# A change to a kernel

A Trainium2 kernel in raw Bass. Each change is traced through the code before it is run; then its result is given, and at the end why.

## The inputs

From the reference program:

~~~python
kernel_name = 'mk_adj_seq_d4_adj_r2_a514d2'
~~~

The reference program's inputs, by name, type and shape:

~~~text
x: float32 [64, 128, 256]
adj: float32 [64, 128, 128]
L0_gnn_Wq: float32 [256, 256]
L0_gnn_bq: float32 [256]
L0_gnn_Wk: float32 [256, 256]
L0_gnn_bk: float32 [256]
L0_gnn_Wv: float32 [256, 256]
L0_gnn_bv: float32 [256]
L0_gnn_Wo: float32 [256, 256]
L0_gnn_bo: float32 [256]
L0_gnn_gamma: float32 [256]
L0_gnn_beta: float32 [256]
L1_gnn_fc_w: float32 [256, 256]
L1_gnn_fc_b: float32 [256]
L1_gnn_q_w: float32 [1, 256]
L1_gnn_q_b: float32 [1]
L1_gnn_k_w: float32 [1, 256]
L1_gnn_k_b: float32 [1]
L2_gnn_W_q: float32 [256, 256]
L2_gnn_b_q: float32 [256]
L2_gnn_W_k: float32 [256, 256]
L2_gnn_b_k: float32 [256]
L2_gnn_W_v: float32 [256, 256]
L2_gnn_b_v: float32 [256]
L2_gnn_w_g: float32 [512]
L2_gnn_b_g: float32 []
L3_gnn_W_fc: float32 [256, 256]
L3_gnn_b_fc: float32 [256]
L3_gnn_w_q: float32 [256, 1]
L3_gnn_b_q: float32 [1]
L3_gnn_w_k: float32 [256, 1]
L3_gnn_b_k: float32 [1]
~~~

## The kernel

This version passes the check below. Parts that the changes do not touch are left out, as marked.

~~~python
from contextlib import ExitStack
import concourse.bass as bass
from concourse import mybir
FP32 = mybir.dt.float32
FP32R = mybir.dt.float32r
BF16 = mybir.dt.bfloat16
ALU = mybir.AluOpType
ACT = mybir.ActivationFunctionType
AX = mybir.AxisListType
B, N, D, H = 64, 128, 256, 8
DK = D // H
P = 128
KT = D // P
HPT = P // DK
PAIRS = B // 2
PN = 2 * N
DV = DK + 1
DX = D + 2
# ... lines 19 to 23 left out
MASKED = 1e9
LEAKY = 0.01
W_SLOTS = ["q0", "k0", "v0", "o0", "fc1", "q2", "k2", "v2", "fc3"]
B_SLOTS = ["v0", "o0", "fc1", "v2", "fc3"]
def wait(eng, sem, value):
    if isinstance(value, int) and value <= 0:
        return
    eng.wait_ge(sem, value)
def steps(eng, first, last, even_first, even_end, emit):
    for t in range(first, even_first):
        emit(t, t % 2)
    with eng.Fori(even_first, even_end - 1, 2) as t:
        emit(t, 0)
        emit(t + 1, 1)
    for t in range(even_end, last + 1):
        emit(t, t % 2)
def within(t, lo, hi):
    return not isinstance(t, int) or lo <= t < hi
def build(nc, x, adj, weights, fc_rev, qk_w, bias_cols, bias_rows, qk_b, gamma, beta, w_g, b_g, eye, out):
    ctx = ExitStack()
    with ctx:
        def sb(name, shape, dt=FP32):
            return ctx.enter_context(nc.sbuf_tensor(name, shape, dt))
        def sem(name):
            return ctx.enter_context(nc.semaphore(name))
        X = sb("X", [P, B * D])
        ADJ = sb("ADJ", [P, B * N])
        w_hi = sb("w_hi", [P, len(W_SLOTS), KT, DX], FP32R)
        w_lo = sb("w_lo", [P, len(W_SLOTS), KT, DX], FP32R)
        ident = sb("ident", [P, P])
        bcol = sb("bcol", [P, 4, KT])
        brow = sb("brow", [96, len(B_SLOTS), DX], BF16)
        ones3 = sb("ones3", [96, P], BF16)
        gamma_b = sb("gamma_b", [P, D])
        beta_b = sb("beta_b", [P, D])
        xin = sb("xin", [P, 2, 2, D])
# ... lines 60 to 66 stand in the diff
        node_b = sb("node_b", [P, 2, 2, 2])
        log_adj = sb("log_adj", [P, 2, 2, N])
        edge_b = sb("edge_b", [P, 2, 2, N])
        att = sb("att", [P, 2, H, N])
        attT = sb("attT", [P, 2, H, N])
        rsum = sb("rsum", [P, 2, H])
        onorm = sb("onorm", [P, 2, D])
        oT_hi = sb("oT_hi", [P, KT, PN], FP32R)
        oT_lo = sb("oT_lo", [P, KT, PN], FP32R)
        yres = sb("yres", [P, 2, D])
        stats = sb("stats", [P, 2, 6])
        mv = sb("mv", [P, 2, 2])
        veps = sb("veps", [P, 2, 1])
        rstd = sb("rstd", [P, 2, 1])
# ... lines 81 to 95 stand in the diff
        XO, QK, VY, PV = bank
        load_x = [sem(f"load_x{c}") for c in range(CHUNKS)]
        load_adj = [sem(f"load_adj{c}") for c in range(CHUNKS)]
# ... lines 99 to 103 left out
        prepared = sem("prepared")
# ... lines 105 to 107 left out
        Xg = X[:, :].rearrange("p (g d) -> p g d", d=D)
        Ag = ADJ[:, :].rearrange("p (g n) -> p g n", n=N)
# ... lines 110 to 130 left out
        def slot(names, name):
            return names.index(name)
        FC = [slot(W_SLOTS, "fc1"), slot(W_SLOTS, "fc3")]
        WV2 = slot(W_SLOTS, "v2")
        FB = [slot(B_SLOTS, "fc1"), slot(B_SLOTS, "fc3")]
# ... lines 136 to 145 left out
        def scalar_prep(act):
            act.dma_start(ident[:, :], eye).then_inc(load_c, 16)
            act.dma_start(fc_raw, fc_rev).then_inc(load_c, 16)
            act.dma_start(qkw, qk_w).then_inc(load_c, 16)
            act.dma_start(bcol[:, :, :], bias_cols[:, 0:4, :]).then_inc(load_c, 16)
            act.dma_start(bfc, bias_cols[:, 4:6, :]).then_inc(load_c, 16)
            act.dma_start(row_raw[:, :, 0:D], bias_rows.partition_broadcast(96)).then_inc(load_c, 16)
            act.dma_start(qkb, qk_b.partition_broadcast(96)).then_inc(load_c, 16)
            act.dma_start(gamma_b[:, :], gamma.partition_broadcast(P)).then_inc(load_c, 16)
# ... lines 155 to 160 stand in the diff
            act.wait_ge(prepared, PREPARED)
            for c in range(LATE, CHUNKS):
# ... lines 163 to 169 stand in the diff
            nc.gpsimd.memset(ln_eps[:, :], LN_EPS).then_inc(prepared, 1)
            nc.gpsimd.memset(row_raw[:, :, D:DX], 0.0).then_inc(prep_p, 1)
            nc.gpsimd.memset(ones3[:, :], 0.0).then_inc(prep_p, 1)
            pool.wait_ge(prep_p, 2)
            for r in (0, 32, 64):
                nc.gpsimd.memset(ones3[r:r + 1, :], 1.0).then_inc(prepared, 1)
        def tensor_prep(pe):
            pe.wait_ge(load_c, 11 * 16)
            for f in range(2):
                for m in range(KT):
                    for t in range(KT):
                        mm = nc.tensor.matmul(PV[:, 4 * f + 2 * m:4 * f + 2 * m + 2],
                                              fc_raw[:, f, t, m * P:(m + 1) * P], qkw[:, f, t, :],
                                              start=(t == 0), stop=(t == KT - 1))
            mm.then_inc(prep_t, 1)
            for f in range(2):
                for t in range(KT):
                    mm = nc.tensor.matmul(VY[0:96, 2 * f:2 * f + 2],
                                          bfc[:, f, t:t + 1].broadcast_to([P, 96]), qkw[:, f, t, :],
                                          start=(t == 0), stop=(t == KT - 1))
            mm.then_inc(prep_t, 1)
        def vector_prep(dve):
            dve.wait_ge(load_w, 16)
            nc.vector.tensor_copy(w_hi[:, :, :, 0:D], w_raw).then_inc(prep_v, 1)
            dve.wait_ge(prep_v, 1)
            nc.vector.tensor_tensor(w_lo[:, :, :, 0:D], w_raw,
                                    w_hi[:, :, :, 0:D].bitcast(FP32), ALU.subtract).then_inc(prepared, 1)
# ... lines 197 to 231 left out
        PREPARED = 2 + 5 + 3 + 1 + 2 + 1 + 3
        def matmul3(o, l_hi, l_lo, r_hi, r_lo, start, stop):
            nc.tensor.matmul(o, l_hi, r_hi, start=start, stop=False)
            nc.tensor.matmul(o, l_lo, r_hi, start=False, stop=False)
            return nc.tensor.matmul(o, l_hi, r_lo, start=False, stop=stop)
        def projected(o, t, j, w, b, cols, par):
            nc.tensor.matmul(o, ones3[:, :], brow[:, b, 0:cols], start=True, stop=False)
            for k in range(KT):
                mm = matmul3(o, xT_hi[:, par, k, j * N:(j + 1) * N], xT_lo[:, par, k, j * N:(j + 1) * N],
                             w_hi[:, w, k, 0:cols], w_lo[:, w, k, 0:cols], False, k == KT - 1)
            return mm
# ... lines 243 to 257 left out
        def attention(layer):
            L = f"{layer}"
# ... lines 260 to 265 left out
            q_ready, q_done = sem("q_ready" + L), sem("q_done" + L)
            k_ready, k_done_a, k_done_v = sem("k_ready" + L), sem("k_done_a" + L), sem("k_done_v" + L)
            v_ready, v_done = sem("v_ready" + L), sem("v_done" + L)
            s_ready, max_done = sem("s_ready" + L), sem("max_done" + L)
            exp_half, mul_half = sem("exp_half" + L), sem("mul_half" + L)
            at_ready, at_done = sem("at_ready" + L), sem("at_done" + L)
            pv_ready, rec_done, norm_done = sem("pv_ready" + L), sem("rec_done" + L), sem("norm_done" + L)
            adj_ready = sem("adj_ready" + L)
            ot_ready, ot_hi, ot_lo = sem("ot_ready" + L), sem("ot_hi" + L), sem("ot_lo" + L)
            y_ready, res_done, st_done = sem("y_ready" + L), sem("res_done" + L), sem("st_done" + L)
            mv_done, ve_done, rstd_done = sem("mv_done" + L), sem("ve_done" + L), sem("rstd_done" + L)
            z_done = sem("z_done" + L)
            log_done, kb_ready, edge_done = sem("log_done" + L), sem("kb_ready" + L), sem("edge_done" + L)
            sum_done = sem("sum_done" + L)
            VB = [VY, XO]
            final = xfinal[layer]
            def start(eng):
                if layer:
                    eng.wait_ge(xfinal[layer - 1], B)
                else:
                    eng.wait_ge(prepared, PREPARED)
            progs["sync"].append(lambda sp: (start(sp), stage_x(sp, layer, staged, xt_ready)))
            def pool_step(t, par):
                for j in range(2):
                    g = 2 * t + j
                    wait(nc.gpsimd, mv_done, g + 1)
                    nc.gpsimd.tensor_tensor(veps[:, j, :], mv[:, j, 1:2], ln_eps[:, :], ALU.add)\
                        .then_inc(ve_done, 1)
                    wait(nc.gpsimd, ve_done, g + 1)
                    wait(nc.gpsimd, final, g - 1)
                    nc.gpsimd.tensor_tensor(rstd[:, j, :], veps[:, j, :], mhalf[:, :], ALU.pow)\
                        .then_inc(rstd_done, 1)
            def pool_prog(pool):
                if normed:
                    start(pool)
                    steps(pool, 0, PAIRS - 1, 2, PAIRS, pool_step)
            progs["gpsimd"].append(pool_prog)
            def transpose_x(pe, i, par):
# ... lines 304 to 310 stand in the diff
                    for j in range(2):
# ... lines 312 to 317 stand in the diff
                        mm = matmul3(o_bank[:, m * PN:(m + 1) * PN],
                                     w_hi[:, w, k, m * P:(m + 1) * P], w_lo[:, w, k, m * P:(m + 1) * P],
                                     xT_hi[:, par, k, :], xT_lo[:, par, k, :], k == 0, k == KT - 1)
                mm.then_inc(ready, 1)
            def scores(pe, g, j, par):
                if normed:
                    wait(pe, exp_half, 2 * g)
                else:
                    wait(pe, sum_done, g)
# ... lines 327 to 333 stand in the diff
                wait(pe, mul_half if normed else exp_half, 2 * g + 2)
                wait(pe, at_done, g)
                for h in range(H):
                    mm = nc.tensor.transpose(AT[:, h, :], att[:, j, h, :], ident[:, :])
                mm.then_inc(at_ready, 1)
            def values(pe, g, j, par):
                wait(pe, at_done, g + 1)
                wait(pe, norm_done, g)
                for h in range(H):
                    mm = nc.tensor.matmul(PV[:, h * DV:(h + 1) * DV], attT[:, j, h, :],
                                          V[:, par, j, h, :], start=True, stop=True)
                mm.then_inc(pv_ready, 1)
            def pe_step(t, par):
                pe = nc.tensor
                a, b, bp = 2 * (t - 1), 2 * (t - 1) + 1, 2 * (t - 1) - 1
# ... lines 349 to 354 stand in the diff
                    pe.wait_ge(k_done_v, t)
                    scores(pe, a, 0, 1 - par)
# ... lines 357 to 430 stand in the diff
                nc.scalar.copy(attT[:, j, :, :], AT[:, :, :]).then_inc(at_done, 1)
            def evac_x(act, i, par):
                act.wait_ge(xt_ready, i + 1)
                wait(act, k_ready, i - 1)
# ... lines 435 to 492 stand in the diff
                evac_x(act, 0, 0)
                steps(act, 0, PAIRS + 1, 4, PAIRS - 2, act_step)
            progs["scalar"].append(act_prog)
            def head_max(dve, g, j, epar):
                dve.wait_ge(s_ready, g + 1)
                wait(dve, exp_half, 2 * (g - 1))
                src = SC[:, :, :]
                if not normed:
                    dve.wait_ge(edge_done, g + 1)
                    wait(dve, at_ready, g - 1)
                    src = att[:, j, :, :]
                    nc.vector.tensor_tensor(src, SC[:, :, :],
                                            edge_b[:, epar, j, :].unsqueeze(1).broadcast_to([P, H, N]),
                                            ALU.add).then_inc(sum_done, 1)
                    dve.wait_ge(sum_done, g + 1)
                nc.vector.tensor_reduce(negmax[:, j, :], src, AX.X, ALU.max, negate=True)\
                    .then_inc(max_done, 1)
            def edge_bias(dve, t, par):
                dve.wait_ge(kb_ready, t + 1)
                dve.wait_ge(log_done, t + 1)
                wait(dve, sum_done, 2 * (t - 1))
                for j in range(2):
                    nc.vector.scalar_tensor_tensor(edge_b[:, par, j, :], VB[j][:, 3 * N:4 * N],
                                                   node_b[:, par, j, 0:1], log_adj[:, par, j, :],
                                                   ALU.add, ALU.add).then_inc(edge_done, 1)
            def clip_adj(dve, t, par):
                wait(dve, mul_half, 4 * (t - 1))
# ... lines 520 to 533 stand in the diff
                nc.vector.reciprocal(rsum[:, j, :], o[:, :, DK]).then_inc(rec_done, 1)
                dve.wait_ge(rec_done, g + 1)
            def finish_norm(dve, g, j, pair):
                norm(dve, g, j)
                o = PV[:, 0:H * DV].rearrange("p (h d) -> p h d", h=H)
                if normed:
                    wait(dve, ot_ready, pair)
                else:
                    wait(dve, final, g - 1)
                nc.vector.tensor_tensor(onorm[:, j, :].rearrange("p (h d) -> p h d", h=H), o[:, :, 0:DK],
                                        rsum[:, j, :].unsqueeze(2).broadcast_to([P, H, DK]),
                                        ALU.mult).then_inc(norm_done, 1)
                if not normed:
                    dve.wait_ge(norm_done, g + 1)
                    xg = X[:, bass.ds(g * D, D)]
                    nc.vector.tensor_tensor(xg, onorm[:, j, :], xg, ALU.add).then_inc(final, 1)
            def low_x(dve, i, par):
# ... lines 551 to 632 stand in the diff
            w = slot(W_SLOTS, "fc" + L)
            br = slot(B_SLOTS, "fc" + L)
            staged = [sem(f"staged{L}_{p}") for p in range(2)]
            xt_ready, xt_hi, xt_lo = sem("xt_ready" + L), sem("xt_hi" + L), sem("xt_lo" + L)
            v_ready, v_done = sem("v_ready" + L), sem("v_done" + L)
            kb_ready, logit_done, leaky_done = sem("kb_ready" + L), sem("logit_done" + L), sem("leaky_done" + L)
            max_done, exp_done, mask_ready = sem("max_done" + L), sem("exp_done" + L), sem("mask_ready" + L)
            pt_ready, pt_done, pv_ready, rec_done = (sem(n + L) for n in ("pt_ready", "pt_done", "pv_ready", "rec_done"))
            final = xfinal[layer]
            VB = [QK, VY]
            KB = SC[:, 0:2, :]
            PT = AT[:, 0:2, :]
# ... lines 645 to 647 left out
            def transpose_x(pe, i, par):
                pe.wait_ge(staged[par], 8 * (i - par) + 16)
                wait(pe, xt_lo, i)
                for k in range(KT):
                    for j in range(2):
                        mm = nc.tensor.transpose(XO[:, k * PN + j * N:k * PN + (j + 1) * N],
                                                 xin[:, par, j, k * P:(k + 1) * P], ident[:, :])
# ... lines 655 to 695 stand in the diff
                wait(act, v_ready, i - 1)
                nc.scalar.copy(xT_hi[:, par, :, :], XO[:, :].rearrange("p (k n) -> p k n", k=KT))\
                    .then_inc(xt_hi, 1)
            def act_step(t, par):
                act = nc.scalar
                if within(t, 0, PAIRS):
                    act.wait_ge(v_ready, t + 1)
                    wait(act, pv_ready, t - 1)
# ... lines 704 to 726 stand in the diff
                nc.vector.tensor_tensor(xT_lo[:, par, :, :], XO[:, :].rearrange("p (k n) -> p k n", k=KT),
# ... lines 728 to 769 stand in the diff
                sp.wait_ge(xfinal[3], 2 * i + 2)
                sp.dma_start(out[bass.ds(i * 2, 2)].rearrange("g p d -> p g d"),
                             X[:, bass.ds(i * 2 * D, 2 * D)].rearrange("p (g d) -> p g d", g=2))\
                    .then_inc(stored, 16)
            sp.wait_ge(stored, 16 * PAIRS)
# ... lines 775 to 785 left out
        def _(sp):
            for part in progs["sync"]:
                part(sp)
# ... lines 789 to 839 left out
~~~

## The check

Each version is built for the chip and then run in the instruction-level simulator with its race detector on. The run must end, and the outputs must be finite and agree with the reference within bounds. A version can fail by a data race, a semaphore race, a deadlock, NaN or inf, wrong values, a read of memory that it has not written, or a refusal by the build. The simulator fills memory that was never written with NaN and refuses most reads of bytes that still belong to an earlier tile. The race detector takes semaphore waits and drains, with what follows from them, as order. Queue order serves between TensorE's matmuls and transposes, except in the row-tile case below; on another engine it does not order a compute instruction's write after an earlier compute instruction's read, whatever the distance. It also counts as data races, when nothing orders them, two engines on one PSUM bank and 32-partition quadrant, reads included; two matmuls from different row tiles of one tiling mode into one bank and quadrant; and two Pool instructions in which different Q7 cores both read or both write the same 16 partitions, the cores being counted from each operand's start partition. A wait on an engine's compute instruction covers its earlier compute instructions. Most reads of SBUF or PSUM bytes last written under another tensor's name are refused, padding included.

## Change 1, to the kernel above

~~~diff
--- before.py
+++ after.py
@@ -60,7 +60,7 @@
         xT_hi = sb("xT_hi", [P, 2, KT, PN], FP32R)
         xT_lo = sb("xT_lo", [P, 2, KT, PN], FP32R)
         QT = sb("QT", [P, 2, KT, PN])
-        KBD = sb("KBD", [P, KT, 2, HPT, N])
+        KBD = sb("KBD", [P, 2, KT, 2, HPT, N])
         V = sb("V", [P, 2, 2, H, DV])
         negmax = sb("negmax", [P, 2, H])
         adjw = sb("adjw", [P, 2, 2, N])
@@ -81,15 +81,14 @@
         mhalf = sb("mhalf", [P, 1])
         eps_col = sb("eps_col", [P, 1])
         ln_eps = sb("ln_eps", [P, 1])
-        VX = sb("VX", [P, 2, 2, DX])
-        mbias = sb("mbias", [P, 2, N])
-        logit = sb("logit", [P, 2, N])
-        leaky = sb("leaky", [P, 2, N])
+        spare = att[:, :, :, :].rearrange("p a h n -> p (a h n)")
+        VX = spare[:, 0:4 * DX].rearrange("p (a j d) -> p a j d", a=2, j=2)
+        mbias, logit, leaky = (spare[:, 4 * DX + n * PN:4 * DX + (n + 1) * PN].rearrange("p (j n) -> p j n", j=2)
+                               for n in range(3))
+        prob, probT = attT[:, 0, 0:2, :], attT[:, 0, 2:4, :]
         nmax1 = sb("nmax1", [P, 2])
-        prob = sb("prob", [P, 2, N])
         psum1 = sb("psum1", [P, 2])
-        prec = sb("prec", [P, 2])
-        probT = sb("probT", [P, 2, N])
+        prec = sb("prec", [P, 2, 2])
         bank = [ctx.enter_context(nc.psum_tensor(f"bank{n}", [P, 512], FP32)) for n in range(4)]
         SC = ctx.enter_context(nc.psum_tensor("SC", [P, H, N], FP32))
         AT = ctx.enter_context(nc.psum_tensor("AT", [P, H, N], FP32))
@@ -155,6 +154,7 @@
             act.dma_start(beta_b[:, :], beta.partition_broadcast(P)).then_inc(load_c, 16)
             act.dma_start(wg_raw, w_g).then_inc(load_c, 16)
             act.dma_start(bg, b_g.partition_broadcast(96)).then_inc(load_c, 16)
+            nc.scalar.preload_act_table_set("natural_log_exp_and_others")
             act.wait_ge(load_c, 11 * 16)
             for s in (0, 2):
                 nc.scalar.mul(bcol[:, s, :], bcol[:, s, :], float(DK) ** -0.5).then_inc(prepared, 1)
@@ -163,7 +163,7 @@
                 act.dma_start(Xg[:, G * c:G * (c + 1), :],
                               x[G * c:G * (c + 1)].rearrange("g p d -> p g d")).then_inc(load_x[c], 16)
         def gpsimd_prep(pool):
-            nc.gpsimd.memset(KBD[:, :, :, :, :], 0.0).then_inc(prepared, 1)
+            nc.gpsimd.memset(KBD[:, :, :, :, :, :], 0.0).then_inc(prepared, 1)
             nc.gpsimd.memset(V[:, :, :, :, DK:DV], 1.0).then_inc(prepared, 1)
             nc.gpsimd.memset(mhalf[:, :], -0.5).then_inc(prepared, 1)
             nc.gpsimd.memset(eps_col[:, :], ADJ_EPS).then_inc(prepared, 1)
@@ -304,7 +304,7 @@
                 pe.wait_ge(staged[par], 8 * (i - par) + 16)
                 wait(pe, xt_lo, i)
                 if normed:
-                    wait(pe, ot_lo, i - 2)
+                    wait(pe, ot_lo, i - 3)
                 else:
                     wait(pe, edge_done, 2 * i)
                 for k in range(KT):
@@ -312,6 +312,43 @@
                         mm = nc.tensor.transpose(XO[:, k * PN + j * N:k * PN + (j + 1) * N],
                                                  xin[:, par, j, k * P:(k + 1) * P], ident[:, :])
                 mm.then_inc(xt_ready, 1)
+            def transpose_out(pe, pair):
+                pe.wait_ge(norm_done, 2 * (pair + 1))
+                wait(pe, xt_lo, pair + 4 if not isinstance(pair, int) else min(pair + 4, PAIRS))
+                for k in range(KT):
+                    for j in range(2):
+                        mm = nc.tensor.transpose(XO[:, k * PN + j * N:k * PN + (j + 1) * N],
+                                                 onorm[:, j, k * P:(k + 1) * P], ident[:, :])
+                mm.then_inc(ot_ready, 1)
+            def project_out(pe, pair):
+                pe.wait_ge(ot_hi, pair + 1)
+                pe.wait_ge(ot_lo, pair + 1)
+                wait(pe, v_done, pair + 3 if not isinstance(pair, int) else min(pair + 3, PAIRS))
+                wo = slot(W_SLOTS, "o0")
+                for j in range(2):
+                    o = VY[:, j * D:(j + 1) * D]
+                    nc.tensor.matmul(o, ones3[:, :], brow[:, slot(B_SLOTS, "o0"), 0:D], start=True, stop=False)
+                    for k in range(KT):
+                        mm = matmul3(o, oT_hi[:, k, j * N:(j + 1) * N], oT_lo[:, k, j * N:(j + 1) * N],
+                                     w_hi[:, wo, k, 0:D], w_lo[:, wo, k, 0:D], False, k == KT - 1)
+                mm.then_inc(y_ready, 1)
+            def project_v(pe, t, par):
+                if normed:
+                    wait(pe, res_done, 2 * (t - 2))
+                else:
+                    wait(pe, xt_lo, t + 1)
+                    wait(pe, edge_done, 2 * t)
+                wait(pe, v_done, t)
+                for j in range(2):
+                    o = VY[:, j * D:(j + 1) * D] if normed else VB[j][:, 0:DX]
+                    mm = projected(o, t, j, wv, bv, D if normed else DX, par)
+                mm.then_inc(v_ready, 1)
+            def spread_keys(pe, t, par):
+                pe.wait_ge(v_done, t + 1)
+                for j in range(2):
+                    mm = nc.tensor.transpose(VB[j][:, 3 * N:4 * N],
+                                             node_b[:, par, j, 1:2].broadcast_to([P, P]), ident[:, :])
+                mm.then_inc(kb_ready, 1)
             def project_t(o_bank, w, par, ready):
                 for m in range(KT):
                     for k in range(KT):
@@ -327,7 +364,7 @@
                 for m in range(KT):
                     mm = nc.tensor.matmul(SC[:, m * HPT:(m + 1) * HPT, :].rearrange("p h n -> p (h n)"),
                                           QT[:, par, m, j * N:(j + 1) * N],
-                                          KBD[:, m, j, :, :].rearrange("p h n -> p (h n)"),
+                                          KBD[:, par, m, j, :, :].rearrange("p h n -> p (h n)"),
                                           start=True, stop=True)
                 mm.then_inc(s_ready, 1)
             def transpose_att(pe, g, j):
@@ -349,6 +386,7 @@
                 proj = within(t, 0, PAIRS)
                 here = within(t, 1, PAIRS + 1)
                 last = within(t, 2, PAIRS + 2)
+                more = within(t, -1, PAIRS - 1)
                 if here:
                     pe.wait_ge(q_done, t)
                     pe.wait_ge(k_done_a, t)
@@ -357,74 +395,50 @@
                 if proj:
                     pe.wait_ge(xt_hi, t + 1)
                     pe.wait_ge(xt_lo, t + 1)
+                    wait(pe, k_done_a, t)
+                    wait(pe, k_done_v, t)
                     project_t(QK, wq, par, q_ready)
                 if last:
                     transpose_att(pe, bp, 1)
+                if normed and more:
+                    transpose_x(pe, t + 1, 1 - par)
                 if proj:
-                    if normed:
-                        wait(pe, res_done, 2 * (t - 2))
-                    else:
-                        wait(pe, edge_done, 2 * t)
-                    wait(pe, v_done, t)
-                    for j in range(2):
-                        o = VY[:, j * D:(j + 1) * D] if normed else VB[j][:, 0:DX]
-                        mm = projected(o, t, j, wv, bv, D if normed else DX, par)
-                    mm.then_inc(v_ready, 1)
-                    pe.wait_ge(q_done, t + 1)
-                    project_t(QK, wk, par, k_ready)
+                    project_v(pe, t, par)
                 if last:
                     pe.wait_ge(v_done, t - 1)
                     values(pe, bp, 1, par)
-                if proj and not normed:
-                    pe.wait_ge(v_done, t + 1)
-                    for j in range(2):
-                        mm = nc.tensor.transpose(VB[j][:, 3 * N:4 * N],
-                                                 node_b[:, par, j, 1:2].broadcast_to([P, P]), ident[:, :])
-                    mm.then_inc(kb_ready, 1)
                 if here:
                     scores(pe, b, 1, 1 - par)
-                if last and normed:
-                    pe.wait_ge(norm_done, 2 * (t - 1))
-                    wait(pe, xt_lo, t + 1 if not isinstance(t, int) else min(t + 1, PAIRS))
-                    for k in range(KT):
-                        for j in range(2):
-                            mm = nc.tensor.transpose(XO[:, k * PN + j * N:k * PN + (j + 1) * N],
-                                                     onorm[:, j, k * P:(k + 1) * P], ident[:, :])
-                    mm.then_inc(ot_ready, 1)
+                if normed and last:
+                    transpose_out(pe, t - 2)
+                if proj:
+                    if not normed:
+                        spread_keys(pe, t, par)
+                    pe.wait_ge(q_done, t + 1)
+                    project_t(QK, wk, par, k_ready)
                 if here:
                     transpose_att(pe, a, 0)
-                if last and normed:
-                    pe.wait_ge(ot_hi, t - 1)
-                    pe.wait_ge(ot_lo, t - 1)
-                    wait(pe, v_done, t + 1 if not isinstance(t, int) else min(t + 1, PAIRS))
-                    for j in range(2):
-                        o = VY[:, j * D:(j + 1) * D]
-                        nc.tensor.matmul(o, ones3[:, :], brow[:, slot(B_SLOTS, "o0"), 0:D],
-                                         start=True, stop=False)
-                        for k in range(KT):
-                            wo = slot(W_SLOTS, "o0")
-                            mm = matmul3(o, oT_hi[:, k, j * N:(j + 1) * N], oT_lo[:, k, j * N:(j + 1) * N],
-                                         w_hi[:, wo, k, 0:D], w_lo[:, wo, k, 0:D], False, k == KT - 1)
-                    mm.then_inc(y_ready, 1)
+                if not normed and more:
+                    transpose_x(pe, t + 1, 1 - par)
+                if normed and last:
+                    project_out(pe, t - 2)
                 if here:
                     pe.wait_ge(v_done, t)
                     values(pe, a, 0, 1 - par)
-                if within(t, -1, PAIRS - 1):
-                    transpose_x(pe, t + 1, 1 - par)
             def pe_prog(pe):
                 start(pe)
                 transpose_x(pe, 0, 0)
                 steps(pe, 0, PAIRS + 1, 4, PAIRS - 2, pe_step)
             progs["tensor"].append(pe_prog)
-            def exps(act, g, j):
-                act.wait_ge(max_done, g + 1)
-                wait(act, at_ready, g - 1)
+            def exps(act, g, j, hf):
+                if hf == 0:
+                    act.wait_ge(max_done, g + 1)
+                    wait(act, at_ready, g - 1)
                 src = SC[:, :, :] if normed else att[:, j, :, :]
-                for h in range(H):
+                for h in range(hf * HPT, (hf + 1) * HPT):
                     ins = nc.scalar.activation(att[:, j, h, :], src[:, h, :], ACT.Exp,
                                                bias=negmax[:, j, h:h + 1])
-                    if h % HPT == HPT - 1:
-                        ins.then_inc(exp_half, 1)
+                ins.then_inc(exp_half, 1)
             def evac_att(act, g, j):
                 act.wait_ge(at_ready, g + 1)
                 wait(act, pv_ready, g - 1)
@@ -435,58 +449,73 @@
                 wait(act, v_ready, i - 1)
                 nc.scalar.copy(xT_hi[:, par, :, :], XO[:, :].rearrange("p (k n) -> p k n", k=KT))\
                     .then_inc(xt_hi, 1)
+            def evac_q(act, t, par):
+                act.wait_ge(q_ready, t + 1)
+                wait(act, s_ready, 2 * (t - 1))
+                for m in range(KT):
+                    ins = nc.scalar.activation(QT[:, par, m, :], QK[:, m * PN:(m + 1) * PN], ACT.Identity,
+                                               bias=bcol[:, cq, m:m + 1], scale=float(DK) ** -0.5)
+                ins.then_inc(q_done, 1)
+            def evac_k(act, t, par):
+                act.wait_ge(k_ready, t + 1)
+                wait(act, s_ready, 2 * (t - 1))
+                for m in range(KT):
+                    for r in range(2):
+                        q = slice(r * DK, (r + 1) * DK)
+                        ins = nc.scalar.activation(
+                            KBD[q, par, m, :, r, :], QK[q, m * PN:(m + 1) * PN].rearrange("p (j n) -> p j n", j=2),
+                            ACT.Identity, bias=bcol[q, ck, m:m + 1])
+                ins.then_inc(k_done_a, 1)
+            def evac_v(act, t, par):
+                act.wait_ge(v_ready, t + 1)
+                wait(act, pv_ready, 2 * (t - 1))
+                if normed:
+                    nc.scalar.copy(V[:, par, :, :, 0:DK],
+                                   VY[:, :].rearrange("p (j h d) -> p j h d", j=2, h=H)).then_inc(v_done, 1)
+                    return
+                wait(act, edge_done, 2 * (t - 1))
+                for j in range(2):
+                    nc.scalar.copy(V[:, par, j, :, 0:DK], VB[j][:, 0:D].rearrange("p (h d) -> p h d", h=H))
+                    ins = nc.scalar.copy(node_b[:, par, j, :], VB[j][:, D:DX])
+                ins.then_inc(v_done, 1)
+            def log_edges(act, t, par):
+                wait(act, edge_done, 2 * (t - 1))
+                nc.scalar.activation(log_adj[:, par, :, :].rearrange("p j n -> p (j n)"),
+                                     ADJ[:, bass.ds(t * PN, PN)], ACT.Ln, bias=eps_col[:, :])\
+                    .then_inc(log_done, 1)
+            def evac_out(act, pair):
+                act.wait_ge(ot_ready, pair + 1)
+                wait(act, y_ready, pair)
+                nc.scalar.copy(oT_hi[:, :, :], XO[:, :].rearrange("p (k n) -> p k n", k=KT)).then_inc(ot_hi, 1)
             def act_step(t, par):
                 act = nc.scalar
                 a, b, bp = 2 * (t - 1), 2 * (t - 1) + 1, 2 * (t - 1) - 1
                 proj = within(t, 0, PAIRS)
                 here = within(t, 1, PAIRS + 1)
                 last = within(t, 2, PAIRS + 2)
-                if here:
-                    exps(act, a, 0)
-                if proj:
-                    act.wait_ge(q_ready, t + 1)
-                    wait(act, s_ready, 2 * (t - 1))
-                    for m in range(KT):
-                        ins = nc.scalar.activation(QT[:, par, m, :], QK[:, m * PN:(m + 1) * PN], ACT.Identity,
-                                                   bias=bcol[:, cq, m:m + 1], scale=float(DK) ** -0.5)
-                    ins.then_inc(q_done, 1)
+                more = within(t, -1, PAIRS - 1)
+                if here:
+                    exps(act, a, 0, 0)
                 if last:
                     evac_att(act, bp, 1)
+                if here:
+                    exps(act, a, 0, 1)
+                if normed and more:
+                    evac_x(act, t + 1, 1 - par)
                 if proj:
-                    act.wait_ge(v_ready, t + 1)
-                    wait(act, pv_ready, 2 * (t - 1))
-                    if normed:
-                        nc.scalar.copy(V[:, par, :, :, 0:DK],
-                                       VY[:, :].rearrange("p (j h d) -> p j h d", j=2, h=H)).then_inc(v_done, 1)
-                    else:
-                        wait(act, edge_done, 2 * (t - 1))
-                        for j in range(2):
-                            nc.scalar.copy(V[:, par, j, :, 0:DK], VB[j][:, 0:D].rearrange("p (h d) -> p h d", h=H))
-                            ins = nc.scalar.copy(node_b[:, par, j, :], VB[j][:, D:DX])
-                        ins.then_inc(v_done, 1)
-                        nc.scalar.activation(log_adj[:, par, :, :].rearrange("p j n -> p (j n)"),
-                                             ADJ[:, bass.ds(t * PN, PN)], ACT.Ln, bias=eps_col[:, :])\
-                            .then_inc(log_done, 1)
-                if last and normed:
-                    act.wait_ge(ot_ready, t - 1)
-                    wait(act, y_ready, t - 2)
-                    nc.scalar.copy(oT_hi[:, :, :], XO[:, :].rearrange("p (k n) -> p k n", k=KT))\
-                        .then_inc(ot_hi, 1)
-                if here:
+                    evac_q(act, t, par)
+                    if not normed:
+                        log_edges(act, t, par)
+                    evac_v(act, t, par)
+                if normed and last:
+                    evac_out(act, t - 2)
+                if here:
+                    exps(act, b, 1, 0)
+                    exps(act, b, 1, 1)
                     evac_att(act, a, 0)
                 if proj:
-                    act.wait_ge(k_ready, t + 1)
-                    wait(act, s_ready, 2 * t)
-                    for m in range(KT):
-                        for r in range(2):
-                            q = slice(r * DK, (r + 1) * DK)
-                            ins = nc.scalar.activation(
-                                KBD[q, m, :, r, :], QK[q, m * PN:(m + 1) * PN].rearrange("p (j n) -> p j n", j=2),
-                                ACT.Identity, bias=bcol[q, ck, m:m + 1])
-                    ins.then_inc(k_done_a, 1)
-                if here:
-                    exps(act, b, 1)
-                if within(t, -1, PAIRS - 1):
+                    evac_k(act, t, par)
+                if not normed and more:
                     evac_x(act, t + 1, 1 - par)
             def act_prog(act):
                 start(act)
@@ -520,14 +549,13 @@
                 nc.vector.tensor_scalar(adjw[:, par, :, :].rearrange("p j n -> p (j n)"),
                                         ADJ[:, bass.ds(t * PN, PN)], ADJ_MIN, None, ALU.max)\
                     .then_inc(adj_ready, 1)
-            def weigh(dve, g, j, t, par):
-                dve.wait_ge(adj_ready, t)
-                for hf in range(2):
-                    dve.wait_ge(exp_half, 2 * g + 1 + hf)
-                    part = att[:, j, hf * HPT:(hf + 1) * HPT, :]
-                    nc.vector.tensor_tensor(part, part,
-                                            adjw[:, par, j, :].unsqueeze(1).broadcast_to([P, HPT, N]),
-                                            ALU.mult).then_inc(mul_half, 1)
+            def weigh(dve, g, j, t, par, hf):
+                if hf == 0:
+                    dve.wait_ge(adj_ready, t)
+                dve.wait_ge(exp_half, 2 * g + 1 + hf)
+                part = att[:, j, hf * HPT:(hf + 1) * HPT, :]
+                nc.vector.tensor_tensor(part, part, adjw[:, par, j, :].unsqueeze(1).broadcast_to([P, HPT, N]),
+                                        ALU.mult).then_inc(mul_half, 1)
             def norm(dve, g, j):
                 dve.wait_ge(pv_ready, g + 1)
                 o = PV[:, 0:H * DV].rearrange("p (h d) -> p h d", h=H)
@@ -551,82 +579,106 @@
                 dve.wait_ge(xt_hi, i + 1)
                 nc.vector.tensor_tensor(xT_lo[:, par, :, :], XO[:, :].rearrange("p (k n) -> p k n", k=KT),
                                         xT_hi[:, par, :, :].bitcast(FP32), ALU.subtract).then_inc(xt_lo, 1)
-            def layer_norm(dve, pair):
+            def residual(dve, pair):
                 dve.wait_ge(y_ready, pair + 1)
                 for j in range(2):
                     g = 2 * pair + j
                     wait(dve, final, g - 1)
                     nc.vector.tensor_tensor(yres[:, j, :], VY[:, j * D:(j + 1) * D],
                                             X[:, bass.ds(g * D, D)], ALU.add).then_inc(res_done, 1)
+            def moments(dve, pair):
                 for j in range(2):
                     g = 2 * pair + j
                     dve.wait_ge(res_done, g + 1)
                     nc.vector.bn_stats(stats[:, j, :], yres[:, j, :]).then_inc(st_done, 1)
-                for j in range(2):
-                    g = 2 * pair + j
-                    dve.wait_ge(prepared, PREPARED)
-                    dve.wait_ge(st_done, g + 1)
-                    wait(dve, z_done, g - 1)
-                    wait(dve, ve_done, g - 1)
+            def aggregate_waits(dve, pair):
+                dve.wait_ge(st_done, 2 * pair + 2)
+                wait(dve, z_done, 2 * pair)
+                wait(dve, ve_done, 2 * pair)
+            def aggregate(dve, pair):
+                for j in range(2):
                     nc.vector.bn_aggr(mv[:, j, :], stats[:, j, :]).then_inc(mv_done, 1)
+            def center(dve, pair):
                 for j in range(2):
                     g = 2 * pair + j
                     dve.wait_ge(mv_done, g + 1)
                     nc.vector.scalar_tensor_tensor(yres[:, j, :], yres[:, j, :], mv[:, j, 0:1], gamma_b[:, :],
                                                    ALU.subtract, ALU.mult).then_inc(z_done, 1)
+            def scale_shift(dve, pair):
                 for j in range(2):
                     g = 2 * pair + j
                     dve.wait_ge(z_done, g + 1)
                     dve.wait_ge(rstd_done, g + 1)
                     nc.vector.scalar_tensor_tensor(X[:, bass.ds(g * D, D)], yres[:, j, :], rstd[:, j, :],
                                                    beta_b[:, :], ALU.mult, ALU.add).then_inc(final, 1)
+            def low_out(dve, pair):
+                dve.wait_ge(ot_hi, pair + 1)
+                nc.vector.tensor_tensor(oT_lo[:, :, :], XO[:, :].rearrange("p (k n) -> p k n", k=KT),
+                                        oT_hi[:, :, :].bitcast(FP32), ALU.subtract).then_inc(ot_lo, 1)
+            def evac_k_dve(dve, t, par):
+                dve.wait_ge(k_ready, t + 1)
+                wait(dve, s_ready, 2 * (t - 1))
+                for m in range(KT):
+                    for r in range(2, HPT):
+                        q = slice(r * DK, (r + 1) * DK)
+                        ins = nc.vector.tensor_scalar(
+                            KBD[q, par, m, :, r, :], QK[q, m * PN:(m + 1) * PN].rearrange("p (j n) -> p j n", j=2),
+                            bcol[q, ck, m:m + 1], None, ALU.add)
+                ins.then_inc(k_done_v, 1)
             def dve_step(t, par):
                 dve = nc.vector
                 a, b, bp = 2 * (t - 1), 2 * (t - 1) + 1, 2 * (t - 1) - 1
                 proj = within(t, 0, PAIRS)
                 here = within(t, 1, PAIRS + 1)
                 last = within(t, 2, PAIRS + 2)
+                older = within(t, 3, PAIRS + 3)
+                more = within(t, -1, PAIRS - 1)
                 if here:
                     head_max(dve, a, 0, 1 - par)
-                    if normed:
-                        weigh(dve, a, 0, t, 1 - par)
+                if normed:
+                    if older:
+                        moments(dve, t - 3)
+                        aggregate_waits(dve, t - 3)
+                    if here:
+                        weigh(dve, a, 0, t, 1 - par, 0)
+                    if older:
+                        aggregate(dve, t - 3)
+                        center(dve, t - 3)
+                    if here:
+                        weigh(dve, a, 0, t, 1 - par, 1)
+                    if more:
+                        low_x(dve, t + 1, 1 - par)
+                    if older:
+                        scale_shift(dve, t - 3)
+                    if proj:
+                        clip_adj(dve, t, par)
                 if last:
                     finish_norm(dve, bp, 1, t - 2)
                 if here:
                     head_max(dve, b, 1, 1 - par)
-                if last and normed:
-                    dve.wait_ge(ot_hi, t - 1)
-                    nc.vector.tensor_tensor(oT_lo[:, :, :], XO[:, :].rearrange("p (k n) -> p k n", k=KT),
-                                            oT_hi[:, :, :].bitcast(FP32), ALU.subtract).then_inc(ot_lo, 1)
-                if proj:
-                    dve.wait_ge(k_ready, t + 1)
-                    wait(dve, s_ready, 2 * t)
-                    for m in range(KT):
-                        for r in range(2, HPT):
-                            q = slice(r * DK, (r + 1) * DK)
-                            ins = nc.vector.tensor_scalar(
-                                KBD[q, m, :, r, :], QK[q, m * PN:(m + 1) * PN].rearrange("p (j n) -> p j n", j=2),
-                                bcol[q, ck, m:m + 1], None, ALU.add)
-                    ins.then_inc(k_done_v, 1)
-                if proj and normed:
-                    clip_adj(dve, t, par)
+                if normed and last:
+                    low_out(dve, t - 2)
                 if proj and not normed:
                     edge_bias(dve, t, par)
                 if here and normed:
-                    weigh(dve, b, 1, t, 1 - par)
-                if last and normed:
-                    layer_norm(dve, t - 2)
+                    weigh(dve, b, 1, t, 1 - par, 0)
+                if proj:
+                    evac_k_dve(dve, t, par)
+                if here and normed:
+                    weigh(dve, b, 1, t, 1 - par, 1)
+                if normed and last:
+                    residual(dve, t - 2)
+                if not normed and more:
+                    low_x(dve, t + 1, 1 - par)
                 if here:
                     finish_norm(dve, a, 0, t - 1)
-                if within(t, -1, PAIRS - 1):
-                    low_x(dve, t + 1, 1 - par)
             def dve_prog(dve):
                 start(dve)
                 if layer == 0:
                     for c in range(CHUNKS):
                         dve.wait_ge(load_adj[c], 16)
                 low_x(dve, 0, 0)
-                steps(dve, 0, PAIRS + 1, 4, PAIRS - 2, dve_step)
+                steps(dve, 0, PAIRS + 1 + normed, 4, PAIRS - 2, dve_step)
             progs["vector"].append(dve_prog)
         def masked_layer(layer):
             L = f"{layer}"
@@ -655,41 +707,39 @@
                 mm.then_inc(xt_ready, 1)
             def pe_step(t, par):
                 pe = nc.tensor
-                proj = within(t, 0, PAIRS)
-                last = within(t, 1, PAIRS + 1)
-                if proj:
+                if within(t, 0, PAIRS):
                     pe.wait_ge(xt_hi, t + 1)
                     pe.wait_ge(xt_lo, t + 1)
                     wait(pe, v_done, t)
                     for j in range(2):
                         mm = projected(VB[j][:, 0:DX], t, j, w, br, DX, par)
                     mm.then_inc(v_ready, 1)
-                if last:
-                    pe.wait_ge(exp_done, 2 * t)
-                    wait(pe, pt_done, t - 1)
+                if within(t, 1, PAIRS + 1):
+                    pe.wait_ge(v_done, t)
+                    wait(pe, logit_done, 2 * (t - 1))
+                    for j in range(2):
+                        mm = nc.tensor.transpose(KB[:, j, :], VX[:, 1 - par, j, D + 1:D + 2].broadcast_to([P, P]),
+                                                 ident[:, :])
+                    mm.then_inc(kb_ready, 1)
+                if within(t, 2, PAIRS + 2):
+                    pe.wait_ge(exp_done, 2 * (t - 1))
+                    wait(pe, pt_done, t - 2)
                     for j in range(2):
                         mm = nc.tensor.transpose(PT[:, j, :], prob[:, j, :], ident[:, :])
                     mm.then_inc(pt_ready, 1)
                 if within(t, 0, PAIRS - 1):
                     transpose_x(pe, t + 1, 1 - par)
-                if proj:
-                    pe.wait_ge(v_done, t + 1)
-                    wait(pe, logit_done, 2 * t)
-                    for j in range(2):
-                        mm = nc.tensor.transpose(KB[:, j, :], VX[:, par, j, D + 1:D + 2].broadcast_to([P, P]),
-                                                 ident[:, :])
-                    mm.then_inc(kb_ready, 1)
-                if last:
-                    pe.wait_ge(pt_done, t)
-                    wait(pe, final, 2 * (t - 1))
+                if within(t, 2, PAIRS + 2):
+                    pe.wait_ge(pt_done, t - 1)
+                    wait(pe, final, 2 * (t - 2))
                     for j in range(2):
                         mm = nc.tensor.matmul(PV[:, j * D:(j + 1) * D], probT[:, j, :],
-                                              VX[:, 1 - par, j, 0:D], start=True, stop=True)
+                                              VX[:, par, j, 0:D], start=True, stop=True)
                     mm.then_inc(pv_ready, 1)
             def pe_prog(pe):
                 start(pe)
                 transpose_x(pe, 0, 0)
-                steps(pe, 0, PAIRS, 2, PAIRS - 2, pe_step)
+                steps(pe, 0, PAIRS + 1, 4, PAIRS - 2, pe_step)
             progs["tensor"].append(pe_prog)
             def evac_x(act, i, par):
                 act.wait_ge(xt_ready, i + 1)
@@ -704,23 +754,23 @@
                     for j in range(2):
                         ins = nc.scalar.copy(VX[:, par, j, :], VB[j][:, 0:DX])
                     ins.then_inc(v_done, 1)
-                if within(t, 1, PAIRS + 1):
-                    act.wait_ge(pt_ready, t)
-                    wait(act, pv_ready, t - 1)
-                    nc.scalar.copy(probT[:, :, :], PT).then_inc(pt_done, 1)
+                if within(t, 2, PAIRS + 2):
+                    act.wait_ge(pt_ready, t - 1)
+                    wait(act, pv_ready, t - 2)
+                    nc.scalar.copy(probT, PT).then_inc(pt_done, 1)
                 if within(t, 0, PAIRS - 1):
                     evac_x(act, t + 1, 1 - par)
-                if within(t, 0, PAIRS):
-                    act.wait_ge(max_done, t + 1)
-                    wait(act, pt_ready, t)
-                    wait(act, rec_done, t)
+                if within(t, 1, PAIRS + 1):
+                    act.wait_ge(max_done, t)
+                    wait(act, pt_ready, t - 1)
+                    wait(act, rec_done, t - 1)
                     for j in range(2):
                         nc.scalar.activation(prob[:, j, :], leaky[:, j, :], ACT.Exp, bias=nmax1[:, j:j + 1],
                                              accum_out=psum1[:, j:j + 1]).then_inc(exp_done, 1)
             def act_prog(act):
                 start(act)
                 evac_x(act, 0, 0)
-                steps(act, 0, PAIRS, 2, PAIRS - 2, act_step)
+                steps(act, 0, PAIRS + 1, 4, PAIRS - 2, act_step)
             progs["scalar"].append(act_prog)
             def low_x(dve, i, par):
                 dve.wait_ge(xt_hi, i + 1)
@@ -728,42 +778,40 @@
                                         xT_hi[:, par, :, :].bitcast(FP32), ALU.subtract).then_inc(xt_lo, 1)
             def dve_step(t, par):
                 dve = nc.vector
+                if within(t, 1, PAIRS + 1):
+                    wait(dve, logit_done, 2 * (t - 1))
+                    nc.vector.tensor_scalar(mbias.rearrange("p j n -> p (j n)"),
+                                            ADJ[:, bass.ds((t - 1) * PN, PN)], -1.0, MASKED, ALU.add, ALU.mult)\
+                        .then_inc(mask_ready, 1)
+                    dve.wait_ge(kb_ready, t)
+                    dve.wait_ge(mask_ready, t)
+                    wait(dve, leaky_done, t - 1)
+                    for j in range(2):
+                        nc.vector.scalar_tensor_tensor(logit[:, j, :], KB[:, j, :], VX[:, 1 - par, j, D:D + 1],
+                                                       mbias[:, j, :], ALU.add, ALU.add).then_inc(logit_done, 1)
+                    dve.wait_ge(logit_done, 2 * t)
+                    wait(dve, exp_done, 2 * (t - 1))
+                    nc.vector.scalar_tensor_tensor(leaky, logit, LEAKY, logit, ALU.mult, ALU.max)\
+                        .then_inc(leaky_done, 1)
+                    dve.wait_ge(leaky_done, t)
+                    nc.vector.tensor_reduce(nmax1[:, :], leaky, AX.X, ALU.max, negate=True).then_inc(max_done, 1)
                 if within(t, 0, PAIRS - 1):
                     low_x(dve, t + 1, 1 - par)
-                if within(t, 0, PAIRS):
-                    wait(dve, logit_done, 2 * t)
-                    nc.vector.tensor_scalar(mbias[:, :, :].rearrange("p j n -> p (j n)"),
-                                            ADJ[:, bass.ds(t * PN, PN)], -1.0, MASKED, ALU.add, ALU.mult)\
-                        .then_inc(mask_ready, 1)
-                    dve.wait_ge(kb_ready, t + 1)
-                    dve.wait_ge(mask_ready, t + 1)
-                    wait(dve, leaky_done, t)
-                    for j in range(2):
-                        nc.vector.scalar_tensor_tensor(logit[:, j, :], KB[:, j, :], VX[:, par, j, D:D + 1],
-                                                       mbias[:, j, :], ALU.add, ALU.add)\
-                            .then_inc(logit_done, 1)
-                    dve.wait_ge(logit_done, 2 * t + 2)
-                    wait(dve, exp_done, 2 * t)
-                    nc.vector.scalar_tensor_tensor(leaky[:, :, :], logit[:, :, :], LEAKY, logit[:, :, :],
-                                                   ALU.mult, ALU.max).then_inc(leaky_done, 1)
-                    dve.wait_ge(leaky_done, t + 1)
-                    nc.vector.tensor_reduce(nmax1[:, :], leaky[:, :, :], AX.X, ALU.max, negate=True)\
-                        .then_inc(max_done, 1)
                 if within(t, 1, PAIRS + 1):
-                    dve.wait_ge(pv_ready, t)
-                    dve.wait_ge(rec_done, t)
-                    for j in range(2):
-                        xg = X[:, bass.ds((2 * (t - 1) + j) * D, D)]
-                        nc.vector.scalar_tensor_tensor(xg, PV[:, j * D:(j + 1) * D], prec[:, j:j + 1], xg,
+                    dve.wait_ge(exp_done, 2 * t)
+                    wait(dve, final, 2 * (t - 2))
+                    nc.vector.reciprocal(prec[:, 1 - par, :], psum1[:, :]).then_inc(rec_done, 1)
+                if within(t, 2, PAIRS + 2):
+                    dve.wait_ge(pv_ready, t - 1)
+                    dve.wait_ge(rec_done, t - 1)
+                    for j in range(2):
+                        xg = X[:, bass.ds((2 * (t - 2) + j) * D, D)]
+                        nc.vector.scalar_tensor_tensor(xg, PV[:, j * D:(j + 1) * D], prec[:, par, j:j + 1], xg,
                                                        ALU.mult, ALU.add).then_inc(final, 1)
-                if within(t, 0, PAIRS):
-                    dve.wait_ge(exp_done, 2 * t + 2)
-                    wait(dve, final, 2 * t)
-                    nc.vector.reciprocal(prec[:, :], psum1[:, :]).then_inc(rec_done, 1)
             def dve_prog(dve):
                 start(dve)
                 low_x(dve, 0, 0)
-                steps(dve, 0, PAIRS, 2, PAIRS - 2, dve_step)
+                steps(dve, 0, PAIRS + 1, 4, PAIRS - 2, dve_step)
             progs["vector"].append(dve_prog)
         def stores(sp):
             with sp.Fori(0, PAIRS) as i:
~~~

### Trace

1. Hunks in order.
 - `KBD` gains a parity axis [P,2,KT,2,HPT,N].
 - `VX`, `mbias`, `logit`, `leaky` become views of `att`; `prob`, `probT` become views of `attT`; `prec` becomes [P,2,2].
 - ACT preparation gains `preload_act_table_set`; the `KBD` memset takes six axes.
 - Attention PE: `transpose_x` waits `ot_lo` at i-3; `transpose_out`, `project_out`, `project_v`, `spread_keys` become helpers; `pe_step` is reordered.
 - Attention ACT: `exps` is split in halves, and the evacuations become helpers and are reordered.
 - Attention DVE: `weigh` is split, layer norm moves to t-3, one more step runs when normed, and `KBD` uses parity.
 - Masked layer: PE, ACT and DVE go from two stages to three (pair t, t-1, t-2), with even_first 4.

2. Space. `KBD` grows by 2·2·4·128·4 = 8192 bytes and `prec` by 8. The removed buffers give back 4·258·4 = 4128 plus 5·1024 = 5120, together 9248. The sum falls by 1048 bytes. The views fit: 4·258 + 3·256 = 1800 of the 2048 elements in `att`, and `prob`/`probT` take four heads of `attT`.

3. Do the views read stale bytes or race across layers? Each view keeps the name `att` or `attT`. `start` waits `xfinal[layer - 1]` at B = 64, and the last `final` follows `pv_ready`, hence every attention read by PE. VX is written by ACT before PE transposes it (`wait_ge(v_done, t)`), and `mbias` by DVE before `mask_ready`. This use is covered.

4. `KBD` parity. Pair t writes slot t%2, and `evac_k` waits `s_ready` at 2(t-1), which counts every score of pairs up to t-2. The zeros for both slots come from the one memset over all axes. `scores` for pair t-1 takes 1-par, the slot written a step earlier.

5. Bank XO in the normed layer, middle step t=10. `transpose_x(11)` waits `xt_lo` 11 and `ot_lo` 8; `low_out(7)` in step 9 brings `ot_lo` to 8, so the old `transpose_out` data is read. `transpose_out(8)` waits `xt_lo` 12, given by `low_x(11)` in step 10, which DVE issues before `finish_norm`. No two engines meet in the bank.

6. Can the normed order lock up at t=10? ACT `evac_out(8)` needs `ot_ready` 9. PE needs `norm_done` 18 from `finish_norm(17)`. DVE reaches that after `weigh` (`exps` of g=18, both issued by ACT before `evac_x`) and `low_x(11)` (`evac_x`, also earlier). `values(17)` needs `at_done` 18, from the early `evac_att`. `residual(8)` needs `project_out(8)`, whose `v_done` 11 comes from `evac_v(10)`. The chain always points backwards.

7. Normed ends. At t=33 PE runs the pair-31 output; the caps give `v_done` 32 and `xt_lo` 32, both reached. At t=34 DVE runs moments through scale of pair 31, which the extra step supplies. The dropped `prepared` wait stands in `start(dve)`.

8. Layer norm reuse. `residual` overwrites `yres` after waiting `final` at g-1, which covers g-2. `aggregate_waits` holds `mv` until `z_done` and `ve_done` reach 2·pair. `stats` is rewritten after `center` waited `mv_done` in the previous step.

9. The unnormed layer at t=0: `project_v(0)`, then `evac_v`, `spread_keys`, and `edge_bias(0)` gives `edge_done` 2. `transpose_x(1)` waits exactly that 2, and ACT `evac_x(1)` comes last in its step. At t=10, `transpose_x(11)` needs `edge_done` 22 from `edge_bias(10)`, which follows `head_max(19)`; PE issued `scores(19)` before it. That order advances too.

10. Masked layer, ACT. The unchanged lines open each step with `act.wait_ge(v_ready, t + 1)` and `wait(act, pv_ready, t - 1)`, then copy VX[par]. After that comes the moved block: `act.wait_ge(pt_ready, t - 1)`, `wait(act, pv_ready, t - 2)`, `nc.scalar.copy(probT, PT).then_inc(pt_done, 1)`. Does `pv_ready` still reach t-1 before ACT's step t? Formerly the PV matmul of pair t-2 ran in PE step t-1; now it runs in PE step t.

11. Hand run of layer 1.
 - t=0: PE projects pair 0; ACT copies VX[0], `v_done` 1; x of pair 1 is transposed and evacuated.
 - t=1: PE projects pair 1, waits `v_done` 1, transposes keys of pair 0, `kb_ready` 1, and transposes x of pair 2. ACT copies VX[1] (`pv_ready` bound 0, skipped), `v_done` 2, evacuates x. DVE makes `max_done` 1, and ACT gives `exp_done` 2. DVE also runs `low_x(2)`.
 - t=2 on PE: projects pair 2, `v_ready` 3; keys of pair 1; waits `exp_done` 2, transposes `prob`, `pt_ready` 1; transposes x of pair 3; then `pe.wait_ge(pt_done, t - 1)`, that is 1.
 - t=2 on ACT: `v_ready` 3 passes, then it waits `pv_ready` ≥ 1 before copying VX[0].

12. Who supplies these? The only `pv_ready` increment is on the PE matmul after the `pt_done` wait. The only `pt_done` increment is on ACT's `probT` copy, behind the `pv_ready` wait. PE stands at `pt_done` ≥ 1 with the value 0; ACT stands at `pv_ready` ≥ 1 with the value 0. Could another path free one of them? Both semaphores are created per masked layer (the `sem(n + L)` generator), and no other printed line increments either. Neither queue can pass its wait. The cycle is closed.

13. Is the wait at t-1 merely conservative? It protects VX slot 0, still to be read as `VX[:, par, j, 0:D]` for pair 0. With two slots and three stages, the copy of pair 2 and the read of pair 0 fall in the same step, and ACT has the copy ahead of `pt_done`.

14. Remaining places. `prec[:, 1 - par, :]` is written for pair t-1 and read as `prec[:, par]` for pair t-2 one step later: the parities agree, and `final` 2(t-2) guards reuse. `preload_act_table_set` is a builder call whose behaviour is not visible; it touches no named buffer.

15. Weighing. Layer 0 is forecast to run through. Layer 1 then stops at its third step on every schedule, with PE and ACT each holding the increment the other needs. No race or wrong value is met earlier in the printed lines, so a deadlock is expected.

Verdict before the run: it deadlocks (chance of passing: 3 in 100).

### Result

The version deadlocked.

~~~text
DeadlockException: Deadlock detected!
simulate(): machine quiescent with 18 timeline(s) still parked — deadlock:
  Core 0: PE waits for ACT, ACT waits for PE.
  The program has branches, so an instruction said to be still to come may never run.
  Core 0: PE is stuck at I-2614 (Matmult, kernel.py:736): pt_done1 (Sem177) is 0 and must be >= 1. ACT I-798 (TensorCopy, kernel.py:760) would add 1, but comes 2 instructions after I-795, where ACT is stuck; 7 more instructions would add to it.
  Core 0: ACT is stuck at I-795 (TensorCopy, kernel.py:755): pv_ready1 (Sem178) is 0 and must be >= 1. PE I-2615 (Matmult, kernel.py:736) would add 1, but comes 1 instruction after I-2614, where PE
~~~

## Trying a fix

Steps 11 to 13 found it: PE's I-2614 lacks `pt_done1` (0, needs 1), ACT's I-795 lacks `pv_ready1` (same values); the message is cut at PE. `VX` reuse needs the t-1 wait, so the `probT` copy must precede it. No other printed place repeats this.

~~~diff
--- before.py
+++ after.py
@@ -749,14 +749,14 @@
             def act_step(t, par):
                 act = nc.scalar
-                if within(t, 0, PAIRS):
-                    act.wait_ge(v_ready, t + 1)
-                    wait(act, pv_ready, t - 1)
-                    for j in range(2):
-                        ins = nc.scalar.copy(VX[:, par, j, :], VB[j][:, 0:DX])
-                    ins.then_inc(v_done, 1)
                 if within(t, 2, PAIRS + 2):
                     act.wait_ge(pt_ready, t - 1)
                     wait(act, pv_ready, t - 2)
                     nc.scalar.copy(probT, PT).then_inc(pt_done, 1)
+                if within(t, 0, PAIRS):
+                    act.wait_ge(v_ready, t + 1)
+                    wait(act, pv_ready, t - 1)
+                    for j in range(2):
+                        ins = nc.scalar.copy(VX[:, par, j, :], VB[j][:, 0:DX])
+                    ins.then_inc(v_done, 1)
                 if within(t, 0, PAIRS - 1):
                     evac_x(act, t + 1, 1 - par)
~~~

In step t, PE reaches `pt_ready` t-1 with `v_done` t and `exp_done` 2(t-1), both from ACT's step t-1. ACT then gives `pt_done` t-1, PE gives `pv_ready` t-1, and only then is `VX[par]` overwritten. DVE's old `VX` read is covered by the earlier `max_done` t-1 wait. No count or space changes. The remaining risk is a fault in the normed layer, which the deadlock kept from running; its printed waits appear consistent, so a pass is likely. Chance of passing: 86 in 100.

The patched version passed the check.

The patched version passed, so with the reordered `act_step` all layers run clean in the simulator; it was not run on a chip. The patch cures the cycle and keeps the `VX` guard; it gives up starting that copy ahead of the `probT` copy. The forecast's "a fault in the normed layer, which the deadlock kept from running" is false: layer 0, using `o0`, is normed; layer 2 had not run.

## Why change 1 failed

A wait cannot stand ahead, on its own queue, of the increment that its satisfier needs; code and message bear this out. Before the change ACT's step-t wait was met by PE step t-1, whose `pt_done` came from ACT step t-1. A chip would hang too: the Trainium skill's PSUM page gives ScalarE's queue as strict FIFO and TensorE's matmuls as starting in program order, and its hang guide names unsatisfiable semaphore waits as a cause.

The trace in hindsight. Steps 11 to 13 decided it: the hand run, the closed pair of waits, and the reason for the guard, two `VX` slots under three stages. Step 10 had asked the right question.

The attention layer that ran before the deadlock is the normed one of steps 5 to 8: only the normed path calls `project_out`, which uses the slot `o0`. The masked layer's `start` is left out, but likely waits `xfinal[0]` as the attention layer's does, so the failing run likely bears out the order that step 6 held; the patched version's pass, with those lines unchanged, bears it out in the simulator.

The failing run did not reach the unnormed layer 2 of step 9; the patched version's pass, with those lines unchanged, supports that step in the simulator. Step 14 left `preload_act_table_set` open; the build accepted it. The runs showed no second fault.

To carry over. When a pipeline gains a stage, recompute for each engine's step which step of the other engine now supplies every slot-reuse wait, and check that no increment this supplier needs sits behind that wait on the same queue.
